# A change to a kernel

A Trainium2 kernel in raw Bass. Each change is traced through the code before it is run; then its result is given, and at the end why.

## The inputs

The reference program's inputs, by name, type and shape:

~~~text
L0_attn_x: float32 [2, 4096, 512]
L0_attn_time_maa_x: float32 [512]
L0_attn_time_maa: float32 [4, 1, 1, 512]
L0_attn_maa_w1: float32 [128, 512]
L0_attn_maa_w2: float32 [4, 32, 512]
L0_attn_decay_w1: float32 [64, 512]
L0_attn_decay_w2: float32 [64, 512]
L0_attn_aaa_w1: float32 [16, 512]
L0_attn_aaa_w2: float32 [16, 512]
L0_attn_kkk_w1: float32 [16, 512]
L0_attn_kkk_w2: float32 [16, 512]
L0_attn_gate_w1: float32 [128, 512]
L0_attn_gate_w2: float32 [128, 512]
L0_attn_ma_w1: float32 [16, 512]
L0_attn_ma_w2: float32 [16, 512]
L0_attn_mk_w1: float32 [16, 512]
L0_attn_mk_w2: float32 [16, 512]
L0_attn_time_decay: float32 [512]
L0_attn_time_faaaa: float32 [512]
L0_attn_time_aaaaa: float32 [512]
L0_attn_time_misc_a: float32 [512]
L0_attn_time_misc_k: float32 [512]
L0_attn_Wr: float32 [512, 512]
L0_attn_Wk: float32 [512, 512]
L0_attn_Wv: float32 [512, 512]
L0_attn_Wo: float32 [512, 512]
L0_attn_ln_w: float32 [512]
L0_attn_ln_b: float32 [512]
L0_ffn_weight_q: int8 [512, 512]
L0_ffn_weight_scale: float32 [512]
L0_ffn_bias: float32 [512]
~~~

## The kernel

This version passes the check below. Parts that the changes do not touch are left out, as marked.

~~~python
from contextlib import ExitStack
import concourse.bass as bass
from concourse import mybir
F32 = mybir.dt.float32
BF16 = mybir.dt.bfloat16
I32 = mybir.dt.int32
ALU = mybir.AluOpType
ACT = mybir.ActivationFunctionType
AX = mybir.AxisListType
P = 128
HS = 32
CHUNK = 32
HALF = CHUNK // 2
TB = 64
DECAY_SCALE = -0.6065306597126334
LN_EPS = 1e-5
GN_EPS = 64e-5
KK_FLOOR = 1e-24
SIG_FLOOR = 2.0 ** -60
SS_SCALE = 2.0 ** 20
LN_SS_SCALE = 20 * 0.6931471805599453
Q_EPS = 1e-6
ROUND = 1.5 * 2.0 ** 23
ONE_WA, ONE_MA, ONE_MK = 80, 112, 48
def count(i, per_tile, k):
    return i * per_tile + k
def rwkv_ffn_kernel(nc, a, out):
    B, T, C = a["x"].shape
    KB = C // P
    QH = P // HS
    NC = TB // CHUNK
    G = KB * B * NC
    GS = KB * B
    TOK = B * TB
    W = KB * TOK
    NT = T // TB
    assert TOK == P and W == 512 and C % P == 0
    with ExitStack() as ctx:
        def sb(name, shape, dt=F32):
            return ctx.enter_context(nc.sbuf_tensor(name, shape, dt))
        def sem(name):
            return ctx.enter_context(nc.semaphore(name))
# ... lines 43 to 53 left out
        AAA, MA, KKK, MK = range(4)
        w_gate2 = sb("w_gate2", [P, C])
        maa_x, faaaa, ln_w, ln_b = (sb(n, [P, KB]) for n in ("maa_x", "faaaa", "ln_w", "ln_b"))
        maa = sb("maa", [P, 4, KB])
        ffn_scale, ffn_bias = sb("ffn_scale", [P, C]), sb("ffn_bias", [P, C])
        ident = sb("ident", [P, P])
# ... lines 60 to 77 left out
        xT = sb("xT", [P, KB, B, TB + 1])
        xx = sb("xx", [P, KB, B, TB])
        mix = xn[:].rearrange("p (k b t) -> p k b t", k=KB, b=B)
        lo = sb("lo", [P, TOK])
        XWA, XK, XV, XRG = range(4)
        xm = [sb(f"xm_{n}", [P, KB, B, TB]) for n in ("wa", "k", "v", "rg")]
        hid = [sb("hid_wa", [P, TOK]), sb("hid_k", [P // 2, TOK]), sb("hid_g", [P, TOK])]
        z = sb("z", [P, W])
        sig = sb("sig", [P, W])
        lnsig = sb("lnsig", [P, W])
        cum = sb("cum", [P, W])
        ga, gma, gmk = sb("ga", [P, W]), sb("gma", [P, W]), sb("gmk", [P, W])
        kraw, kk, sq, rn = (sb(n, [P, W]) for n in ("kraw", "kk", "sq", "rn"))
        kmod = sb("kmod", [P, G, CHUNK])
        kept = sb("kept", [P, W])
# ... lines 93 to 97 left out
        aq = sb("aq", [P, 2, G, CHUNK])
        aq_state = sb("aq_state", [P, 3, G, CHUNK])
        bt, kt = sb("bt", [P, G, CHUNK]), sb("kt", [P, G, CHUNK])
        spare = w_ffn_int[:].rearrange("p k n two -> p (k n two)").bitcast(F32)
        spare_used = [0]
        def in_spare(groups):
            lo_, hi_ = spare_used[0], spare_used[0] + groups * HS
            assert hi_ <= KB * C * 2
            spare_used[0] = hi_
            return spare[:, lo_:hi_].rearrange("p (g t) -> p g t", t=HS)
        vT = sb("vT", [P, G, HS])
        vT_raw = in_spare(G)
        v_sum = sb("v_sum", [P, G])
        qk = in_spare(G)
        qkT = sb("qkT", [P, G, HS])
        rk = sb("rk", [P, G])
        stacked = sb("stacked", [P, 2, G, 2, HS])
        streamed = sb("streamed", [P, 3, 2, G, CHUNK])
        first = sb("first", [P, 6, G, CHUNK])
        pw = sb("pw", [P, G, 2, CHUNK])
        pt = in_spare(G)
        te = in_spare(G)
        km = spare[:, spare_used[0]:spare_used[0] + 3 * G * CHUNK].rearrange("p (j g t) -> p j g t", j=3, t=CHUNK)
        bt2, kt2 = (in_spare(2 * G).rearrange("p (g h) t -> p g h t", h=2) for _ in range(2))
        tx = sb("tx", [P, G, CHUNK])
        rhs_sb = sb("rhs_sb", [P, GS, HS])
        u2 = sb("u2", [P, GS, 2, HS])
        gate = sb("gate", [P, W])
        rkv = sb("rkv", [P, W])
        xres = sb("xres", [P, C])
        y_sb, yc = sb("y_sb", [P, W]), sb("yc", [P, W])
        ysq = sq
        gn_var = sb("gn_var", [P, G])
        gn_rstd = rn
        bn2, mv2, rs2 = sb("bn2", [P, 6]), sb("mv2", [P, 2]), sb("rs2", [P, 2])
        x2n = sb("x2n", [P, C])
        qs = sb("qs", [P, 3])
        q_bf = sb("q_bf", [P, C], BF16)
        qT = sb("qT", [P, KB, TOK], BF16)
        x2b = sb("x2b", [P, C])
        o_sb = sb("o_sb", [P, C])
        fb = [ctx.enter_context(nc.psum_tensor(f"bank{n}", [P, 512], F32)) for n in range(4)]
        bank_a, bank_b = (ctx.enter_context(nc.psum_tensor(f"bank_{n}", [P, 1024], F32)) for n in "ab")
        MIX_BANK = (1, 3, 2, 0)
        (x_loaded, res_loaded, stored, mix_loaded, project_loaded, loaded, zeroed, pool_const, const_done, masks_done,
         ffn_done) = (
            sem(n) for n in ("x_loaded", "res_loaded", "stored", "mix_loaded", "project_loaded", "loaded", "zeroed",
                             "pool_const", "const_done", "masks_done", "ffn_done"))
        (p_xT, p_lo, p_xm, p_hid, p_hg, p_z, p_gates, p_k, p_v, p_r) = (
            sem(f"p_{n}") for n in "xT lo xm hid hg z gates k v r".split())
        (v_st1, v_shift1, v_xx, v_mix, v_xm, v_w, v_cum, v_kk, v_sqT, v_kss, v_ss, v_rn, v_kkn, v_a, v_b,
         v_wm, v_k, v_q) = (
            sem(f"v_{n}") for n in
            "st1 shift1 xx mix xm w cum kk sqT kss ss rn kkn a b wm k q".split())
        (a_xn, a_carry, a_xT, a_lo, a_hid, a_hg, a_z, a_sig, a_a, a_ma, a_mk, a_k, a_sq, a_lnsig, a_p, a_pinv,
         a_lnss, a_rn, a_ew, a_v) = (
            sem(f"a_{n}") for n in
            "xn carry xT lo hid hg z sig a ma mk k sq lnsig p pinv lnss rn ew v".split())
        g_rs1, g_xm, g_keep, g_kp, g_kz, g_kkp = (sem(f"g_{n}") for n in "rs1 xm keep kp kz kkp".split())
        (p_sb, p_sk, p_pw, p_t4, p_t, p_rhs, p_u, p_s, p_g) = (
            sem(f"p_{n}") for n in "sb sk pw t4 t rhs u s g".split())
        (v_vraw, v_vsum, v_vT, v_qkT, v_rk, v_blT, v_klT, v_pm, v_km, v_ptT, v_sums, v_te, v_t4,
         v_teT, v_t, v_rhs, v_state, v_rkv) = (
            sem(f"v_{n}") for n in
            "vraw vsum vT qkT rk blT klT pm km ptT sums te t4 teT t rhs state rkv".split())
        a_pw, a_u, a_y, a_g, a_b2, a_k2, a_vT2 = (sem(f"a_{n}") for n in "pw u y g b2 k2 vT2".split())
        g_qk, g_qkf, g_rkv, g_aqs = (sem(f"g_{n}") for n in "qk qkf rkv aqs".split())
        a_e, a_tx = sem("a_e"), sem("a_tx")
        keys_moved, queries_moved = (sem(f"{n}_moved") for n in ("keys", "queries"))
        p_o, p_qT, p_ffn = (sem(f"p_{n}") for n in "o qT ffn".split())
        (v_ysqT, v_yvar, v_yrs, v_z1, v_yg, v_x2, v_st2, v_x2n, v_qs, v_q1, v_q2, v_ffn) = (
            sem(f"v_{n}") for n in "ysqT yvar yrs z1 yg x2 st2 x2n qs q1 q2 ffn".split())
        a_ysq, a_lnv, a_rstd, a_affine, a_qT = (sem(f"a_{n}") for n in "ysq lnv rstd affine qT".split())
        g_z3, g_rs2, g_x2b, g_out = (sem(f"g_{n}") for n in "z3 rs2 x2b out".split())
        x_tiles = a["x"].rearrange("b (n t) c -> n b t c", t=TB)
        out_tiles = out.rearrange("b (n t) c -> n b t c", t=TB)
        def rows(name):
            return a[name].rearrange("(k p) n -> p k n", p=P)
        R1 = a["decay_w1"].shape[1]
        R2 = a["aaa_w1"].shape[1]
        RG = a["maa_w2"].shape[1]
        LIN = 64
        assert R1 <= LIN and R2 <= 16 and RG == HS
        mix_loads = [(maa_x[:], a["time_maa_x"]), (maa[:], a["time_maa"]), (w_maa1[:], rows("maa_w1"))] + [
            (w_maa2[RG * g:RG * (g + 1), :], a["maa_w2"][g]) for g in range(4)]
        mix_padded_loads = [
            (w_hwa[:, :, 0:R1], rows("decay_w1")),
            (w_hwa[:, :, LIN:LIN + R2], rows("aaa_w1")),
            (w_hwa[:, :, LIN + HS:LIN + HS + R2], rows("ma_w1")),
            (w_hk[:, :, 0:R2], rows("kkk_w1")),
            (w_hk[:, :, HS:HS + R2], rows("mk_w1")),
        ]
        project_loads = [
            (w_k[:], rows("Wk")),
            (w_dec2[0:R1, :], a["decay_w2"]),
            (w_dec2[ONE_WA:ONE_WA + 1, :], a["time_decay"]),
            (w_wa2[LIN:LIN + R2, :], a["aaa_w2"]),
            (w_wa2[ONE_WA:ONE_WA + 1, :], a["time_aaaaa"]),
            (w_wa2[LIN + HS:LIN + HS + R2, :], a["ma_w2"]),
            (w_wa2[ONE_MA:ONE_MA + 1, :], a["time_misc_a"]),
            (w_k2[0:R2, :], a["kkk_w2"]),
# ... lines 199 to 202 left out
        other_loads = [
# ... lines 204 to 207 left out
            (ffn_scale[:], a["weight_scale"].partition_broadcast(P)),
            (ffn_bias[:], a["bias"].partition_broadcast(P)),
            (w_o[:], rows("Wo")),
        ]
        MIX_LOADED = 16 * (len(mix_loads) + len(mix_padded_loads))
        PROJECT_LOADED = 16 * len(project_loads)
        LOADED = 16 * len(other_loads)
        block = ctx.enter_context(nc.Block())
        def quad(h):
            return slice(HS * h, HS * h + HS)
        def two_heads(h):
            return slice(2 * HS * h, 2 * HS * h + 2 * HS)
        def pairs(bank):
            return bank[:].rearrange("p (g j t) -> p g j t", j=2, t=CHUNK)
        RHS, OUT, NEW, SOL = range(4)
        def step_part(part):
            return bank_b[:].rearrange("p (g j t) -> p g j t", j=4, t=CHUNK)[:, :, part, :]
        POWERS = 3
        @block.sync
        def _(sp):
            def load_x(i):
                sp.wait_ge(a_xn, count(i, 1, 0))
                for b in range(B):
                    sp.dma_start(xin[b * TB:(b + 1) * TB, :], x_tiles[i, b]).then_inc(x_loaded, 16)
            def load_residual(m):
                sp.wait_ge(stored, count(m, 32, 0))
                sp.wait_ge(g_x2b, count(m, 1, 0))
                sp.wait_ge(v_x2n, count(m, 1, 0))
                for b in range(B):
                    sp.dma_start(xres[b * TB:(b + 1) * TB, :], x_tiles[m, b]).then_inc(res_loaded, 16)
            def store(m):
                sp.wait_ge(g_out, count(m, 1, 1))
                for b in range(B):
                    sp.dma_start(out_tiles[m, b], o_sb[b * TB:(b + 1) * TB, :]).then_inc(stored, 16)
# ... lines 242 to 255 left out
            def move_queries(m):
                sp.wait_ge(g_aqs, count(m, 1, 1))
                sp.wait_ge(p_rhs, count(m, NC, 0))
                for pair in range(2):
                    sp.dma_start(streamed[P // 2:, :, pair], aq_state[two_heads(pair)]).then_inc(queries_moved, 16)
            def move_keys(m):
                sp.wait_ge(v_km, count(m, 1, 1))
                sp.wait_ge(v_klT, count(m, 1, 1))
                sp.wait_ge(p_rhs, count(m, NC, 0))
                for pair in range(2):
                    sp.dma_start(streamed[:P // 2, :, pair], km[two_heads(pair)]).then_inc(keys_moved, 16)
# ... lines 267 to 287 left out
        def _(pool):
            steps = [0]
            def then(ins):
                steps[0] += 1
                ins.then_inc(pool_const, 1)
                pool.wait_ge(pool_const, steps[0])
            def keep(t, base, per_row, per_col, compare=ALU.is_ge, fill=0.0):
                then(pool.affine_select(out=t, in_=t, compare_op=compare, fill=fill, base=base,
                                        pattern=[[per_col, t.shape[1]]], channel_multiplier=per_row))
# ... lines 297 to 322 left out
            def masks():
# ... lines 324 to 336 left out
                nc.gpsimd.tensor_tensor(ident_half[:], ident32[:, 0:HALF], ident32[:, HALF:],
                                        ALU.add).then_inc(pool_const, 1)
                steps[0] += 1
                pool.wait_ge(pool_const, steps[0])
                nc.gpsimd.tensor_tensor(first[:, 1, :, HALF:], ident_half[:].unsqueeze(1).to_broadcast([P, G, HALF]),
                                        ident_half[:].unsqueeze(1).to_broadcast([P, G, HALF]),
                                        ALU.mult).then_inc(masks_done, 1)
            def by_chunk(t):
                return t[:].rearrange("p (g t) -> p g t", t=CHUNK)
            def mul(out_, in0, in1):
                return nc.gpsimd.tensor_tensor(out_, in0, in1, ALU.mult)
            def add(out_, in0, in1):
                return nc.gpsimd.tensor_tensor(out_, in0, in1, ALU.add)
            def norm_rstd(i):
                pool.wait_ge(v_st1, count(i, 3, 3))
                nc.gpsimd.tensor_tensor(rs1[:, 1:2], rs1[:, 0:1], minus_half[:], ALU.pow).then_inc(g_rs1, 1)
            def mixed_inputs(i, first, last):
                for n in range(first, last + 1):
                    pool.wait_ge(v_xm, count(i, 4, n + 1))
                    add(xm[n][:], xm[n][:], xT[:, :, :, 1:]).then_inc(g_xm, 1)
            def kept_keys(i):
                pool.wait_ge(v_k, count(i, 1, 0))
                pool.wait_ge(a_a, count(i, 1, 1))
                pool.wait_ge(a_ma, count(i, 1, 1))
                mul(kept[:], ga[:], gma[:]).then_inc(g_keep, 1)
            def keys_undecayed(i):
                pool.wait_ge(a_pinv, count(i, 1, 1))
                pool.wait_ge(a_k, count(i, 1, 1))
                mul(kmod[:], by_chunk(kraw), pinv[:, :, 1:]).then_inc(g_kp, 1)
            def removals_undecayed(i):
                pool.wait_ge(a_pinv, count(i, 1, 1))
                pool.wait_ge(v_kkn, count(i, 1, 1))
                mul(kkp[:], by_chunk(kk), pinv[:, :, 1:]).then_inc(g_kkp, 1)
            def keys_weighted(i):
                pool.wait_ge(g_kp, count(i, 1, 1))
                pool.wait_ge(a_ew, count(i, 1, 1))
                mul(kmod[:], kmod[:], by_chunk(z)).then_inc(g_kz, 1)
            def bonus(m):
                pool.wait_ge(v_q, count(m, 1, 1))
                pool.wait_ge(v_k, count(m, 1, 1))
                mul(qk, aq[:, 1], kt[:]).then_inc(g_qk, 1)
            def weighted_bonus(m):
                pool.wait_ge(v_qkT, count(m, 1, 1))
                by_block = qkT[:].rearrange("p (k n) t -> p k n t", k=KB)
                mul(by_block, by_block, faaaa_T[:].unsqueeze(2).to_broadcast([P, KB, B * NC, HS])).then_inc(g_qkf, 1)
            def bonus_values(m):
                pool.wait_ge(v_rk, count(m, 1, 1))
                mul(qkT[:], vT_raw, rk[:].unsqueeze(2).to_broadcast([P, G, HS])).then_inc(g_rkv, 1)
            def state_queries(m):
                pool.wait_ge(v_q, count(m, 1, 1))
                pool.wait_ge(queries_moved, count(m, 32, 0))
                whole = pinv[:, :, 0:1]
                mul(aq_state[:, 0:2], aq[:], whole.unsqueeze(1).to_broadcast([P, 2, G, CHUNK]))
                mul(aq_state[:, 2], ident32[:].unsqueeze(1).to_broadcast([P, G, HS]),
                    whole.to_broadcast([P, G, HS])).then_inc(g_aqs, 1)
            def add_bonus(n):
                pool.wait_ge(a_affine, count(n, 1, 1))
                add(yc[:], yc[:], rkv[:]).then_inc(g_z3, 1)
            def norm2_rstd(n):
                pool.wait_ge(v_st2, count(n, 3, 3))
                nc.gpsimd.tensor_tensor(rs2[:, 1:2], rs2[:, 0:1], minus_half[:], ALU.pow).then_inc(g_rs2, 1)
            def residual_bias(n):
                pool.wait_ge(v_x2, count(n, 1, 1))
                add(x2b[:], xres[:], ffn_bias[:]).then_inc(g_x2b, 1)
            def finish_rows(n):
                pool.wait_ge(g_x2b, count(n, 1, 1))
                pool.wait_ge(v_ffn, count(n, 1, 1))
                add(o_sb[:], o_sb[:], x2b[:]).then_inc(g_out, 1)
            def tile_step(i, mix=True, project=True, solve=True, finish=True):
                j, m, n = i + 1, i - 1, i - 2
# ... lines 407 to 427 left out
                if mix:
                    mixed_inputs(j, XWA, XWA)
                    mixed_inputs(j, XK, XK)
                    mixed_inputs(j, XV, XV)
                    mixed_inputs(j, XRG, XRG)
                if finish:
                    finish_rows(n)
            constants()
            tile_step(-1, project=False, solve=False, finish=False)
            masks()
            tile_step(0, solve=False, finish=False)
            pool.wait_ge(masks_done, 1)
            pool.wait_ge(loaded, LOADED)
            pool.wait_ge(ffn_done, 2)
            tile_step(1, finish=False)
            for i in range(2, NT - 1):
                tile_step(i)
            tile_step(NT - 1, mix=False)
            tile_step(NT, mix=False, project=False)
            tile_step(NT + 1, mix=False, project=False, solve=False)
        @block.scalar
        def _(act):
            def run(out_, in_, func, **kw):
                return nc.scalar.activation(out_, in_, func, **kw)
            def normalised(i):
                act.wait_ge(v_shift1, count(i, 1, 1))
                act.wait_ge(p_lo, count(i, 1, 0))
                run(xn[:], xin[:], ACT.Identity, scale=rs1[:, 1:2], bias=shift1[:]).then_inc(a_xn, 1)
            def front_transposed(i):
                act.wait_ge(g_xm, count(i, 4, 0))
                act.wait_ge(v_mix, count(i, 1, 0))
                run(xT[:, :, :, 0:1], xT[:, :, :, TB:TB + 1], ACT.Copy).then_inc(a_carry, 1)
                act.wait_ge(a_carry, count(i, 1, 1))
                act.wait_ge(p_xT, count(i, 1, 1))
                run(xT[:, :, :, 1:], fb[3][:].rearrange("p (k b t) -> p k b t", k=KB, b=B),
                    ACT.Copy).then_inc(a_xT, 1)
            def low_rank(i):
                act.wait_ge(p_lo, count(i, 1, 1))
                run(lo[:], fb[3][:, 0:TOK], ACT.Tanh).then_inc(a_lo, 1)
            def hidden(i, n):
                act.wait_ge(p_hid, count(i, 2, n + 1))
                if n == 0:
                    run(hid[0][0:LIN, :], fb[3][0:LIN, 0:TOK], ACT.Tanh)
                    run(hid[0][LIN:, :], fb[3][LIN:, 0:TOK], ACT.Identity, bias=one_wa[LIN:, :]).then_inc(a_hid, 1)
                else:
                    run(hid[1][0:HS, :], fb[2][0:HS, 0:TOK], ACT.Tanh)
                    run(hid[1][HS:, :], fb[2][HS:LIN, 0:TOK], ACT.Identity, bias=one_k[HS:LIN, :]).then_inc(a_hid, 1)
            def gate_hidden(i):
                act.wait_ge(p_hg, count(i, 1, 1))
                act.wait_ge(p_g, count(i, 1, 0))
                run(hid[2][:], fb[1][:, 0:TOK], ACT.Tanh).then_inc(a_hg, 1)
            def keys(i):
                act.wait_ge(p_k, count(i, 1, 1))
                act.wait_ge(g_kp, count(i, 1, 0))
                run(kraw[:], fb[0][:], ACT.Copy, scale=-1.0).then_inc(a_k, 1)
            def decay_raw(i):
                act.wait_ge(p_z, count(i, 1, 1))
                run(z[:], fb[0][:], ACT.Copy).then_inc(a_z, 1)
            def decay_gate(i):
                act.wait_ge(p_z, count(i, 1, 1))
                run(sig[:], fb[0][:], ACT.Sigmoid).then_inc(a_sig, 1)
            def squares(i):
                act.wait_ge(v_kk, count(i, 1, 1))
                act.wait_ge(v_sqT, count(i, 1, 0))
                if i >= 2:
                    act.wait_ge(v_ysqT, count(i - 2, 1, 1))
                run(sq[:], kk[:], ACT.Square).then_inc(a_sq, 1)
            def a_gate(i):
                act.wait_ge(p_gates, count(i, 1, 1))
                act.wait_ge(v_b, count(i, 1, 0))
                run(ga[:], fb[0][:], ACT.Sigmoid, scale=-1.0).then_inc(a_a, 1)
            def ma_gate(i):
                act.wait_ge(p_gates, count(i, 1, 1))
                run(gma[:], fb[2][:], ACT.Sigmoid, scale=-1.0).then_inc(a_ma, 1)
            def mk_gate(i):
                act.wait_ge(p_gates, count(i, 1, 1))
                run(gmk[:], fb[3][:], ACT.Sigmoid).then_inc(a_mk, 1)
            def log_sigmoid(i):
                act.wait_ge(a_sig, count(i, 1, 1))
                act.wait_ge(v_w, count(i, 1, 0))
                run(lnsig[:], sig[:], ACT.Ln, bias=sig_floor[:]).then_inc(a_lnsig, 1)
            def log_squares(i):
                act.wait_ge(v_ss, count(i, 1, 1))
                run(kss[:], kss[:], ACT.Ln, scale=SS_SCALE).then_inc(a_lnss, 1)
            def key_deviation(i):
                act.wait_ge(a_lnss, count(i, 1, 1))
                run(kss[:], kss[:], ACT.Exp, scale=-0.5, bias=ss_shift[:]).then_inc(a_rn, 1)
            def exponentials(i):
                act.wait_ge(v_cum, count(i, 1, 1))
                cum_c = cum[:].rearrange("p (g t) -> p g t", t=CHUNK)
                act.wait_ge(g_aqs, count(i, 1, 0))
                run(pinv[:, :, 0:CHUNK], cum_c, ACT.Exp, scale=DECAY_SCALE).then_inc(a_pinv, 1)
                run(pdec[:, :, 0:CHUNK], cum_c, ACT.Exp, scale=-DECAY_SCALE).then_inc(a_p, 1)
            def key_decay(i):
                act.wait_ge(v_wm, count(i, 1, 1))
                run(z[:], z[:], ACT.Exp).then_inc(a_ew, 1)
            def values(i):
                act.wait_ge(p_v, count(i, 1, 1))
                act.wait_ge(v_vraw, count(i, 1, 0))
                run(val[:], fb[1][:], ACT.Copy).then_inc(a_v, 1)
            def power(m, k):
                act.wait_ge(p_pw, count(m, POWERS, k + 1))
                run(pw[:, :, 0, :], pairs(bank_a)[:, :, 0, :], ACT.Copy).then_inc(a_pw, 1)
            def crossing(m):
                act.wait_ge(v_pm, count(m, 1, 1))
                act.wait_ge(v_sums, count(m, POWERS, 0))
                run(first[:, 1, :, 0:HALF], pairs(bank_a)[:, :, 0, HALF:], ACT.Identity,
                    scale=mask_half[:, 0:1]).then_inc(a_e, 1)
            def inverse_blocks(m):
                act.wait_ge(v_t4, count(m, 1, 1))
                act.wait_ge(p_u, count(m, NC, 0))
                for a in range(2):
                    c = slice(a * HALF, (a + 1) * HALF)
                    ins = run(tx[:, :, c], pw[:, :, 1, HALF:], ACT.Identity, scale=mask_half[:, a * HALF:a * HALF + 1])
                ins.then_inc(a_tx, 1)
            def by_parity(out_, in_):
                run(out_[:, :, 0, :], in_, ACT.Identity, scale=parity[:, 0:1])
                return run(out_[:, :, 1, :], in_, ACT.Identity, scale=parity[:, 1:2])
            def solution(m, c):
                act.wait_ge(p_u, count(m, NC, c + 1))
                by_parity(u2, step_part(SOL)).then_inc(a_u, 1)
            def removal_pairs(m):
                act.wait_ge(v_b, count(m, 1, 1))
                act.wait_ge(p_sb, count(m, 1, 0))
                act.wait_ge(keys_moved, count(m, 32, 0))
                by_parity(bt2, bt[:]).then_inc(a_b2, 1)
            def key_pairs(m):
                act.wait_ge(v_k, count(m, 1, 1))
                act.wait_ge(p_sk, count(m, 1, 0))
                by_parity(kt2, kt[:]).then_inc(a_k2, 1)
            def value_pairs(m):
                act.wait_ge(v_vT, count(m, 1, 1))
                act.wait_ge(p_rhs, count(m, NC, 0))
                for pair in range(2):
                    for h in range(2):
                        ins = run(stacked[:P // 2, pair, :, h, :], vT[two_heads(pair)], ACT.Identity,
                                  scale=parity[two_heads(pair), h:h + 1])
                ins.then_inc(a_vT2, 1)
            def outputs(m, c):
                act.wait_ge(v_state, count(m, NC, c + 2))
                act.wait_ge(v_z1, count(m, 1, 0))
                run(y_sb[:].rearrange("p (g c t) -> p g c t", c=NC, t=CHUNK)[:, :, c, :],
                    step_part(OUT), ACT.Copy).then_inc(a_y, 1)
            def output_gate(m):
                act.wait_ge(p_g, count(m, 1, 1))
                act.wait_ge(v_yg, count(m, 1, 0))
                run(gate[:], fb[2][:], ACT.Copy).then_inc(a_g, 1)
            def squared_heads(n):
                act.wait_ge(a_y, count(n, NC, NC))
                act.wait_ge(v_ysqT, count(n, 1, 0))
                act.wait_ge(v_sqT, min(count(n + 1, 1, 1), NT))
                run(ysq[:], y_sb[:], ACT.Square).then_inc(a_ysq, 1)
            def exp_tables():
                nc.scalar.preload_act_table_set("natural_log_exp_and_others")
            def log_variance(n):
                act.wait_ge(v_yvar, count(n, 1, 1))
                run(gn_var[:], gn_var[:], ACT.Ln, scale=1.0 / HS, bias=gn_eps[:]).then_inc(a_lnv, 1)
            def inverse_deviation(n):
                act.wait_ge(a_lnv, count(n, 1, 1))
                run(gn_var[:], gn_var[:], ACT.Exp, scale=-0.5).then_inc(a_rstd, 1)
            def head_affine(n):
                act.wait_ge(v_z1, count(n, 1, 1))
                for k in range(KB):
                    c = slice(k * TOK, (k + 1) * TOK)
                    ins = run(yc[:, c], yc[:, c], ACT.Identity, scale=ln_w[:, k:k + 1], bias=ln_b[:, k:k + 1])
                ins.then_inc(a_affine, 1)
            def quantised(n):
                act.wait_ge(p_qT, count(n, 1, 1))
                run(qT[:], fb[1][:].bitcast(BF16)[:, 0:W].rearrange("p (k t) -> p k t", k=KB),
                    ACT.Copy).then_inc(a_qT, 1)
            def tile_step(i, mix=True, project=True, solve=True, finish=True):
# ... lines 599 to 620 left out
                if project:
                    decay_raw(i)
                    decay_gate(i)
                if solve:
                    power(m, 1)
                if finish:
                    head_affine(n)
                if solve:
                    value_pairs(m)
                if project:
                    log_sigmoid(i)
                if mix:
                    normalised(j)
                if solve:
                    power(m, 2)
                if project:
                    values(i)
                if mix:
                    front_transposed(j)
                if project:
                    log_squares(i)
                    exp_tables()
                    key_decay(i)
                    key_deviation(i)
                    exponentials(i)
                if mix:
                    low_rank(j)
                if solve:
                    inverse_blocks(m)
                    solution(m, 0)
                    output_gate(m)
                if project:
                    gate_hidden(i)
                if finish:
                    quantised(n)
                if mix:
                    hidden(j, 0)
                    hidden(j, 1)
                if solve:
                    outputs(m, 0)
            act.wait_ge(const_done, 1)
            tile_step(-1, project=False, solve=False, finish=False)
            tile_step(0, solve=False, finish=False)
            act.wait_ge(ffn_done, 1)
            tile_step(1, finish=False)
            for i in range(2, NT - 1):
                tile_step(i)
            tile_step(NT - 1, mix=False)
            tile_step(NT, mix=False, project=False)
            tile_step(NT + 1, mix=False, project=False, solve=False)
        @block.vector
        def _(dve):
            V = nc.vector
            def tt(out_, in0, in1, op):
                return V.tensor_tensor(out_, in0, in1, op)
            def by_chunk(t):
                return t[:].rearrange("p (g t) -> p g t", t=CHUNK)
            def norm_input(i):
                dve.wait_ge(x_loaded, count(i, 32, 32))
                V.bn_stats(bn1[:], xin[:]).then_inc(v_st1, 1)
            def norm_moments(i):
                dve.wait_ge(v_st1, count(i, 3, 1))
                V.memset(rs1[:], 0.0)
                V.bn_aggr(mv1[:], bn1[:]).then_inc(v_st1, 1)
            def norm_variance(i):
                dve.wait_ge(v_st1, count(i, 3, 2))
                V.tensor_scalar(rs1[:, 0:1], mv1[:, 1:2], LN_EPS, None, ALU.add).then_inc(v_st1, 1)
            def norm_shift(i):
                dve.wait_ge(g_rs1, count(i, 1, 1))
                dve.wait_ge(a_xn, count(i, 1, 0))
                V.scalar_tensor_tensor(shift1[:], mv1[:, 0:1], -1.0, rs1[:, 1:2], ALU.mult,
                                       ALU.mult).then_inc(v_shift1, 1)
            def shift_difference(i):
                dve.wait_ge(a_xT, count(i, 1, 1))
                tt(xx[:], xT[:, :, :, 0:TB], xT[:, :, :, 1:], ALU.subtract).then_inc(v_xx, 1)
            def shift_mix(i):
                dve.wait_ge(v_xx, count(i, 1, 1))
                for k in range(KB):
                    ins = V.scalar_tensor_tensor(mix[:, k], xx[:, k], maa_x[:, k:k + 1], xT[:, k, :, 1:],
                                                 ALU.mult, ALU.add)
                ins.then_inc(v_mix, 1)
            def mixed_inputs(i, first, last):
                for n in range(first, last + 1):
                    dve.wait_ge(p_xm, count(i, 1, 1))
                    g = (1, 2, 3, 0)[n]
                    bank = fb[MIX_BANK[n]]
                    for k in range(KB):
                        ins = V.scalar_tensor_tensor(
                            xm[n][:, k], bank[:, k * TOK:(k + 1) * TOK].rearrange("p (b t) -> p b t", b=B),
                            maa[:, g, k:k + 1], xx[:, k], ALU.add, ALU.mult)
                    ins.then_inc(v_xm, 1)
            def removal_keys(i):
                dve.wait_ge(p_gates, count(i, 1, 1))
                dve.wait_ge(a_k, count(i, 1, 1))
                tt(kk[:], fb[1][:], kraw[:], ALU.subtract).then_inc(v_kk, 1)
            def decay_sums(i):
                dve.wait_ge(a_sig, count(i, 1, 1))
                V.tensor_tensor_scan(cum[:, ::-1], chunk_reset[:], sig[:, ::-1], 0.0, ALU.mult,
                                     ALU.add).then_inc(v_cum, 1)
            def squares_turned(i):
                dve.wait_ge(a_sq, count(i, 1, 1))
                V.transpose(by_chunk(rn), by_chunk(sq)).then_inc(v_sqT, 1)
            def squares_summed(i):
                dve.wait_ge(v_sqT, count(i, 1, 1))
                V.tensor_reduce(kss[:], by_chunk(rn), AX.X, ALU.add).then_inc(v_kss, 1)
            def squares_floored(i):
                dve.wait_ge(v_kss, count(i, 1, 1))
                V.tensor_scalar(kss[:], kss[:], KK_FLOOR, None, ALU.max).then_inc(v_ss, 1)
            def decay_floor(i):
                dve.wait_ge(a_lnsig, count(i, 1, 1))
                dve.wait_ge(a_z, count(i, 1, 1))
                tt(z[:], z[:], lnsig[:], ALU.min).then_inc(v_w, 1)
            def key_decay(i):
                dve.wait_ge(v_w, count(i, 1, 1))
                dve.wait_ge(a_mk, count(i, 1, 1))
                V.scalar_tensor_tensor(z[:], z[:], -0.5, gmk[:], ALU.add, ALU.mult).then_inc(v_wm, 1)
            def key_norm_spread(i):
                dve.wait_ge(a_rn, count(i, 1, 1))
                V.transpose(by_chunk(rn), kss[:].unsqueeze(2).to_broadcast([P, G, CHUNK])).then_inc(v_rn, 1)
            def removal_directions(i):
                dve.wait_ge(v_rn, count(i, 1, 1))
                tt(kk[:], kk[:], rn[:], ALU.mult).then_inc(v_kkn, 1)
            def removals_undecayed(i):
                dve.wait_ge(a_a, count(i, 1, 1))
                dve.wait_ge(g_kkp, count(i, 1, 1))
                V.scalar_tensor_tensor(bt[:], by_chunk(ga), -1.0, kkp[:], ALU.add, ALU.mult).then_inc(v_b, 1)
            def keys_undecayed(i):
                dve.wait_ge(g_keep, count(i, 1, 1))
                dve.wait_ge(g_kz, count(i, 1, 1))
                dve.wait_ge(g_qk, count(i, 1, 0))
                V.scalar_tensor_tensor(kt[:], by_chunk(kept), -1.0, kmod[:], ALU.add, ALU.mult).then_inc(v_k, 1)
            def removals_decayed(i):
                dve.wait_ge(v_kkn, count(i, 1, 1))
                dve.wait_ge(a_p, count(i, 1, 1))
                dve.wait_ge(p_sk, count(i, 1, 0))
                dve.wait_ge(g_aqs, count(i, 1, 0))
                tt(aq[:, 0], by_chunk(kk), pdec[:, :, 0:CHUNK], ALU.mult).then_inc(v_a, 1)
            def queries_decayed(i):
                dve.wait_ge(p_r, count(i, 1, 1))
                dve.wait_ge(a_p, count(i, 1, 1))
                dve.wait_ge(p_sk, count(i, 1, 0))
                dve.wait_ge(g_aqs, count(i, 1, 0))
                dve.wait_ge(g_qk, count(i, 1, 0))
                tt(aq[:, 1], by_chunk(fb[2]), pdec[:, :, 1:], ALU.mult).then_inc(v_q, 1)
            def values_turned(m):
                dve.wait_ge(a_v, count(m, 1, 1))
                V.transpose(vT_raw, by_chunk(val)).then_inc(v_vraw, 1)
            def values_summed(m):
                dve.wait_ge(v_vraw, count(m, 1, 1))
                V.tensor_reduce(v_sum[:], vT_raw, AX.X, ALU.add).then_inc(v_vsum, 1)
            def values_centred(m):
                dve.wait_ge(v_vsum, count(m, 1, 1))
                dve.wait_ge(a_vT2, count(m, 1, 0))
                V.scalar_tensor_tensor(vT[:], v_sum[:].unsqueeze(2).to_broadcast([P, G, HS]), -1.0 / HS, vT_raw,
                                       ALU.mult, ALU.add).then_inc(v_vT, 1)
            def keys_turned(m):
                dve.wait_ge(v_k, count(m, 1, 1))
                dve.wait_ge(p_sk, count(m, 1, 1))
                dve.wait_ge(keys_moved, count(m, 32, 0))
                V.transpose(km[:, 2], kt[:]).then_inc(v_klT, 1)
            def removals_turned(m):
                dve.wait_ge(v_b, count(m, 1, 1))
                dve.wait_ge(p_sb, count(m, 1, 1))
                V.transpose(first[:, 3 + 2 * (m % 2)], bt[:]).then_inc(v_blT, 1)
            def scores_b(m):
                dve.wait_ge(p_sb, count(m, 1, 1))
                own = 2 + 2 * (m % 2)
                tt(first[:, 0:own + 1:own].rearrange("p j g t -> p g j t"), pairs(bank_a), mask_b[:].unsqueeze(1).to_broadcast([P, G, 2, CHUNK]),
                   ALU.mult).then_inc(v_pm, 1)
            def scores_turned(m):
                dve.wait_ge(v_pm, count(m, 1, 1))
                V.transpose(pt, first[:, 0]).then_inc(v_ptT, 1)
            def scores_k(m):
                dve.wait_ge(p_sk, count(m, 1, 1))
                dve.wait_ge(keys_moved, count(m, 32, 0))
                tt(km[:, 0:2].rearrange("p j g t -> p g j t"), pairs(bank_b), mask_k[:].unsqueeze(1).to_broadcast([P, G, 2, CHUNK]),
                   ALU.mult).then_inc(v_km, 1)
            def power(m, k):
                dve.wait_ge(p_pw, count(m, POWERS, k + 1))
                dve.wait_ge(a_pw, count(m, POWERS, k + 1))
                V.transpose(pt, pairs(bank_a)[:, :, 0, :]).then_inc(v_ptT, 1)
                before = first[:, 1] if k == 0 else pw[:, :, 1, :]
                tt(pw[:, :, 1, :], pairs(bank_a)[:, :, 1, :], before, ALU.add).then_inc(v_sums, 1)
            def half_inverse(m):
                dve.wait_ge(p_t4, count(m, 1, 1))
                tt(te[:, :, HALF:], bank_a[:, 0:G * CHUNK].rearrange("p (g t) -> p g t", t=CHUNK)[:, :, 0:HALF],
                   pw[:, :, 1, 0:HALF], ALU.add).then_inc(v_te, 1)
                tt(pw[:, :, 1, HALF:], bank_a[:, 0:G * CHUNK].rearrange("p (g t) -> p g t", t=CHUNK)[:, :, HALF:],
                   pw[:, :, 1, HALF:], ALU.add).then_inc(v_t4, 1)
            def half_turned(m):
                dve.wait_ge(v_te, count(m, 1, 1))
                V.transpose(pt, te).then_inc(v_teT, 1)
            def inverse(m):
                dve.wait_ge(p_t, count(m, 1, 1))
                dve.wait_ge(a_tx, count(m, 1, 1))
                tt(tx[:, :, HALF:], bank_a[:, 0:G * HALF].rearrange("p (g t) -> p g t", t=HALF), tx[:, :, HALF:],
                   ALU.add).then_inc(v_t, 1)
            def right_hand_sides(m, c):
                dve.wait_ge(p_rhs, count(m, NC, c + 1))
                V.transpose(rhs_sb[:], step_part(RHS)).then_inc(v_rhs, 1)
            def update_state(m, c):
                dve.wait_ge(p_s, count(m, NC, c + 1))
                for h in range(QH):
                    to = stacked[quad(2 + h % 2), h // 2, :, h % 2, :].rearrange("p (g c) t -> p g c t", c=NC)
                    ins = V.transpose(to[:, :, 1 - c, :], step_part(NEW)[quad(h)])
                ins.then_inc(v_state, 1)
            def bonus_sums(m):
                dve.wait_ge(g_qkf, count(m, 1, 1))
                V.tensor_reduce(rk[:], qkT[:], AX.X, ALU.add).then_inc(v_rk, 1)
            def bonus_rows(m):
                dve.wait_ge(g_qk, count(m, 1, 1))
                V.transpose(qkT[:], qk).then_inc(v_qkT, 1)
            def bonus(m):
                dve.wait_ge(g_rkv, count(m, 1, 1))
                dve.wait_ge(g_z3, count(m, 1, 0))
                V.transpose(by_chunk(rkv), qkT[:]).then_inc(v_rkv, 1)
            def heads_turned(n):
                dve.wait_ge(a_ysq, count(n, 1, 1))
                V.transpose(by_chunk(gn_rstd), by_chunk(ysq)).then_inc(v_ysqT, 1)
            def head_variance(n):
                dve.wait_ge(v_ysqT, count(n, 1, 1))
                V.tensor_reduce(gn_var[:], by_chunk(gn_rstd), AX.X, ALU.add).then_inc(v_yvar, 1)
            def deviation_spread(n):
                dve.wait_ge(a_rstd, count(n, 1, 1))
                V.transpose(by_chunk(gn_rstd), gn_var[:].unsqueeze(2).to_broadcast([P, G, CHUNK])).then_inc(v_yrs, 1)
            def head_norm(n):
                dve.wait_ge(v_yrs, count(n, 1, 1))
                tt(yc[:], y_sb[:], gn_rstd[:], ALU.mult).then_inc(v_z1, 1)
            def gate_heads(n):
                dve.wait_ge(g_z3, count(n, 1, 1))
                dve.wait_ge(a_g, count(n, 1, 1))
                tt(yc[:], yc[:], gate[:], ALU.mult).then_inc(v_yg, 1)
            def residual(n):
                dve.wait_ge(p_o, count(n, 1, 1))
                dve.wait_ge(res_loaded, count(n, 32, 32))
                tt(xres[:], fb[0][:], xres[:], ALU.add).then_inc(v_x2, 1)
            def residual_stats(n):
                dve.wait_ge(v_x2, count(n, 1, 1))
                V.bn_stats(bn2[:], xres[:]).then_inc(v_st2, 1)
            def residual_moments(n):
                dve.wait_ge(v_st2, count(n, 3, 1))
                V.memset(rs2[:], 0.0)
                V.bn_aggr(mv2[:], bn2[:]).then_inc(v_st2, 1)
            def residual_variance(n):
                dve.wait_ge(v_st2, count(n, 3, 2))
                V.tensor_scalar(rs2[:, 0:1], mv2[:, 1:2], LN_EPS, None, ALU.add).then_inc(v_st2, 1)
            def second_norm(n):
                dve.wait_ge(g_rs2, count(n, 1, 1))
                V.tensor_scalar(x2n[:], xres[:], mv2[:, 0:1], rs2[:, 1:2], ALU.subtract, ALU.mult).then_inc(v_x2n, 1)
            def row_maximum(n):
                dve.wait_ge(v_x2n, count(n, 1, 1))
                V.tensor_reduce(qs[:, 0:1], x2n[:], AX.X, ALU.max, apply_absolute_value=True).then_inc(v_qs, 1)
            def row_scale(n):
                dve.wait_ge(v_qs, count(n, 3, 1))
                V.tensor_scalar(qs[:, 1:2], qs[:, 0:1], Q_EPS, 1.0 / 127.0, ALU.max, ALU.mult).then_inc(v_qs, 1)
            def row_inverse(n):
                dve.wait_ge(v_qs, count(n, 3, 2))
                V.reciprocal(qs[:, 2:3], qs[:, 1:2]).then_inc(v_qs, 1)
            def scaled_rows(n):
                dve.wait_ge(v_qs, count(n, 3, 3))
                V.tensor_scalar(x2n[:], x2n[:], qs[:, 2:3], ROUND, ALU.mult, ALU.add).then_inc(v_q1, 1)
            def quantised_rows(n):
                dve.wait_ge(v_q1, count(n, 1, 1))
                V.tensor_scalar(q_bf[:], x2n[:], ROUND, 127.0, ALU.subtract, ALU.min).then_inc(v_q2, 1)
            def feed_forward(n):
                dve.wait_ge(p_ffn, count(n, 1, 1))
                V.scalar_tensor_tensor(o_sb[:], fb[1][:], qs[:, 1:2], ffn_scale[:], ALU.mult,
                                       ALU.mult).then_inc(v_ffn, 1)
            def tile_step(i, mix=True, project=True, solve=True, finish=True):
                j, m, n = i + 1, i - 1, i - 2
# ... lines 891 to 965 left out
                if mix:
                    mixed_inputs(j, XWA, XWA)
                    mixed_inputs(j, XK, XK)
                    mixed_inputs(j, XV, XV)
                if solve:
                    bonus(m)
                if mix:
                    mixed_inputs(j, XRG, XRG)
                if project:
                    removals_undecayed(i)
# ... lines 976 to 995 left out
        def _(pe):
            mm = nc.tensor.matmul
            def full(bank, weights, x, blocks, n=TOK):
                for o in blocks:
                    for k in range(KB):
                        ins = mm(bank[:, o * n:(o + 1) * n], weights[:, k, o * P:(o + 1) * P],
                                 x[:, k].rearrange("p b t -> p (b t)"), start=(k == 0), stop=(k == KB - 1))
                return ins
            def second(bank, weights, hidden, blocks):
                for o in blocks:
                    ins = mm(bank[:, o * TOK:(o + 1) * TOK], weights[:, o * P:(o + 1) * P], hidden[:],
                             start=True, stop=True)
                return ins
            def systems(groups):
                return [(n, g, quad(h)) for n, g in groups for h in range(QH)]
            ALL = systems([(g, g) for g in range(G)])
            def head_pairs(groups):
                return [(n, g, two_heads(h)) for n, g in groups for h in range(QH // 2)]
            def step_systems(c):
                return systems([(j, j * NC + c) for j in range(GS)])
            def step_pairs(c):
                return head_pairs([(j, j * NC + c) for j in range(GS)])
            def both(t):
                return t.rearrange("p h t -> p (h t)")
            def transposed_input(i):
                pe.wait_ge(a_xn, count(i, 1, 1))
                pe.wait_ge(a_mk, count(i, 1, 0))
                for k in range(KB):
                    ins = nc.tensor.transpose(fb[3][:, k * TOK:(k + 1) * TOK], xn[:, k * P:(k + 1) * P], ident[:])
                ins.then_inc(p_xT, 1)
            def low_rank(i):
                pe.wait_ge(v_mix, count(i, 1, 1))
                full(fb[3], w_maa1, mix, [0]).then_inc(p_lo, 1)
            def mixed_inputs(i):
                pe.wait_ge(a_lo, count(i, 1, 1))
                pe.wait_ge(a_hg, count(i, 1, 0))
                pe.wait_ge(v_q, count(i, 1, 0))
                pe.wait_ge(a_sig, count(i, 1, 0))
                if i >= 2:
                    pe.wait_ge(a_g, count(i - 2, 1, 1))
                if i >= 3:
                    pe.wait_ge(v_x2, count(i - 3, 1, 1))
                for o in range(KB):
                    for n in (XWA, XK, XV, XRG):
                        g = quad((1, 2, 3, 0)[n])
                        ins = mm(fb[MIX_BANK[n]][:, o * TOK:(o + 1) * TOK], w_maa2[g, o * P:(o + 1) * P], lo[g, :],
                                 start=True, stop=True)
                ins.then_inc(p_xm, 1)
            def hidden(i, n):
                x, w = ((xm[XWA], w_hwa), (xm[XK], w_hk))[n]
                pe.wait_ge(g_xm, count(i, 4, n + 1))
                pe.wait_ge(v_xm, count(i, 4, n + 2))
                full(fb[(3, 2)[n]], w, x, [0]).then_inc(p_hid, 1)
            def keys(i, blocks):
                if blocks[0] == 0:
                    pe.wait_ge(g_xm, count(i, 4, XK + 1))
                    pe.wait_ge(v_xm, count(i, 4, XRG + 1))
                ins = full(fb[0], w_k, xm[XK], blocks)
                if blocks[-1] == KB - 1:
                    ins.then_inc(p_k, 1)
            def gates(i):
# ... lines 1057 to 1061 left out
                for o in range(KB):
                    for n in (AAA, MA, KKK, MK):
                        bank = fb[(0, 2, 1, 3)[n]]
                        rows_ = quad((2, 3, 0, 1)[n])
                        w, h = ((w_wa2, hid[0]), (w_wa2, hid[0]), (w_k2, hid[1]), (w_k2, hid[1]))[n]
                        ins = mm(bank[:, o * TOK:(o + 1) * TOK], w[rows_, o * P:(o + 1) * P], h[rows_, :],
                                 start=True, stop=True)
                ins.then_inc(p_gates, 1)
            def decay_gate(i):
                pe.wait_ge(a_a, count(i, 1, 1))
                second(fb[0], w_dec2, hid[0], range(KB)).then_inc(p_z, 1)
            def queries(i, blocks):
                if blocks[0] == 0:
                    pe.wait_ge(g_xm, count(i, 4, XRG + 1))
                    pe.wait_ge(a_ma, count(i, 1, 1))
                ins = full(fb[2], w_r, xm[XRG], blocks)
                if blocks[-1] == KB - 1:
                    ins.then_inc(p_r, 1)
            def gate_hidden(i):
                pe.wait_ge(a_v, count(i, 1, 1))
                full(fb[1], w_gate1, xm[XRG], [0]).then_inc(p_hg, 1)
            def values(i, blocks):
                if blocks[0] == 0:
                    pe.wait_ge(g_xm, count(i, 4, XV + 1))
                    pe.wait_ge(v_kk, count(i, 1, 1))
                ins = full(fb[1], w_v, xm[XV], blocks)
                if blocks[-1] == KB - 1:
                    ins.then_inc(p_v, 1)
            def output_gate(m):
                pe.wait_ge(a_hg, count(m, 1, 1))
                pe.wait_ge(v_q, min(count(m + 1, 1, 1), NT))
                second(fb[2], w_gate2, hid[2], range(KB)).then_inc(p_g, 1)
            def scores(bank, keys_):
                for n, g, q in head_pairs([(g, g) for g in range(G)]):
                    ins = mm(bank[q, 64 * n:64 * n + 64], both(keys_[q, g]),
                             aq[q, :, g], start=True, stop=True)
                return ins
            def scores_b(m):
                pe.wait_ge(v_q, count(m, 1, 1))
                pe.wait_ge(a_b2, count(m, 1, 1))
                pe.wait_ge(v_t, count(m, 1, 0))
                scores(bank_a, bt2).then_inc(p_sb, 1)
            def scores_k(m):
                pe.wait_ge(a_k2, count(m, 1, 1))
                pe.wait_ge(a_y, count(m, NC, 0))
                scores(bank_b, kt2).then_inc(p_sk, 1)
            def power(m, k):
                if k == 0:
                    pe.wait_ge(a_e, count(m, 1, 1))
                else:
                    pe.wait_ge(v_sums, count(m, POWERS, k))
# ... lines 1113 to 1117 left out
            def half_inverse(m):
                pe.wait_ge(v_sums, count(m, POWERS, POWERS))
                pe.wait_ge(v_ptT, count(m, POWERS + 1, POWERS + 1))
                for n, g, q in ALL:
                    ins = mm(bank_a[q, CHUNK * n:CHUNK * (n + 1)], pt[q, g, :], pw[q, g, 1, :], start=True, stop=True)
                ins.then_inc(p_t4, 1)
            def inverse(m):
                pe.wait_ge(v_teT, count(m, 1, 1))
                pe.wait_ge(v_t4, count(m, 1, 1))
                for n, g, q in ALL:
                    ins = mm(bank_a[q, HALF * n:HALF * (n + 1)], pt[q, g, :], pw[q, g, 1, HALF:], start=True, stop=True)
                ins.then_inc(p_t, 1)
            def from_values_and_state(m, c):
                bank = bank_b
                if c == 0:
                    pe.wait_ge(a_vT2, count(m, 1, 1))
# ... lines 1134 to 1138 left out
                for j in range(GS):
                    g = j * NC + c
                    for pair in range(2):
                        ins = mm(bank[two_heads(pair), 4 * CHUNK * j:4 * CHUNK * j + 3 * CHUNK],
                                 both(stacked[:, pair, g]), streamed[:, :, pair, g],
                                 start=(j % 4 == 0), stop=False, skip_group_check=True)
                ins.then_inc(p_rhs, 1)
            def solve_step(m, c):
                bank = bank_b
                pe.wait_ge(v_t, count(m, 1, 1))
                pe.wait_ge(v_rhs, count(m, NC, c + 1))
                for j, g, q in step_systems(c):
                    ins = mm(bank[q, 4 * CHUNK * j + 3 * CHUNK:4 * CHUNK * (j + 1)], tx[q, g, :], rhs_sb[q, j, :],
                             start=False, stop=True, skip_group_check=True)
                ins.then_inc(p_u, 1)
# ... lines 1154 to 1164 left out
            def project_out(n, blocks):
# ... lines 1166 to 1170 left out
                if blocks[-1] == KB - 1:
                    ins.then_inc(p_o, 1)
            def quantised(n):
                pe.wait_ge(v_q2, count(n, 1, 1))
                pe.wait_ge(v_xm, min(count(n + 3, 4, XWA + 1), 4 * NT))
                pe.wait_ge(a_hg, min(count(n + 2, 1, 1), NT))
                for k in range(KB):
                    ins = nc.tensor.transpose(fb[1][:].bitcast(BF16)[:, k * TOK:(k + 1) * TOK],
                                              q_bf[:, k * P:(k + 1) * P], ident_bf[:])
                ins.then_inc(p_qT, 1)
            def feed_forward(n):
                pe.wait_ge(a_qT, count(n, 1, 1))
                for k in range(KB):
                    ins = mm(fb[1][:], qT[:, k, :], w_ffn[:, k, :], start=(k == 0), stop=(k == KB - 1))
                ins.then_inc(p_ffn, 1)
# ... lines 1186 to 1265 left out
def kernel(**inputs):
# ... lines 1267 to 1269 left out
    def turned(v):
        return np.ascontiguousarray(np.asarray(v).T)
    def by_channel(v):
        v = np.asarray(v)
        v = v.reshape(*v.shape[:-1], v.shape[-1] // P, P)
        return np.ascontiguousarray(np.moveaxis(v, -1, 0))
# ... lines 1276 to 1290 left out
    for n, v in laid.items():
        arrays[f"in_{n}"] = v
        args[n] = nc.dram_tensor(f"in_{n}", v.shape, mybir.dt.from_np(v.dtype), kind="ExternalInput").ap()
    out = nc.dram_tensor("out", laid["x"].shape, F32, kind="ExternalOutput").ap()
# ... lines 1295 to 1298 left out
~~~

## The check

Each version is built for the chip and then run in the instruction-level simulator with its race detector on. The run must end, and the outputs must be finite and agree with the reference within bounds. A version can fail by a data race, a semaphore race, a deadlock, NaN or inf, wrong values, a read of memory that it has not written, or a refusal by the build. The simulator fills memory that was never written with NaN and refuses most reads of bytes that still belong to an earlier tile. The race detector takes semaphore waits and drains, with what follows from them, as order. Queue order serves between TensorE's matmuls and transposes, except in the row-tile case below; on another engine it does not order a compute instruction's write after an earlier compute instruction's read, whatever the distance. It also counts as data races, when nothing orders them, two engines on one PSUM bank and 32-partition quadrant, reads included; two matmuls from different row tiles of one tiling mode into one bank and quadrant; and two Pool instructions in which different Q7 cores both read or both write the same 16 partitions, the cores being counted from each operand's start partition. A wait on an engine's compute instruction covers its earlier compute instructions. Most reads of SBUF or PSUM bytes last written under another tensor's name are refused, padding included.

## Change 1, to the kernel above

~~~diff
--- before.py
+++ after.py
@@ -128,7 +128,7 @@
         y_sb, yc = sb("y_sb", [P, W]), sb("yc", [P, W])
         ysq = sq
         gn_var = sb("gn_var", [P, G])
-        gn_rstd = rn
+        gn_rstd = yc
         bn2, mv2, rs2 = sb("bn2", [P, 6]), sb("mv2", [P, 2]), sb("rs2", [P, 2])
         x2n = sb("x2n", [P, C])
         qs = sb("qs", [P, 3])
@@ -162,7 +162,7 @@
             "vraw vsum vT qkT rk blT klT pm km ptT sums te t4 teT t rhs state rkv".split())
         a_pw, a_u, a_y, a_g, a_b2, a_k2, a_vT2 = (sem(f"a_{n}") for n in "pw u y g b2 k2 vT2".split())
         g_qk, g_qkf, g_rkv, g_aqs = (sem(f"g_{n}") for n in "qk qkf rkv aqs".split())
-        a_e, a_tx = sem("a_e"), sem("a_tx")
+        a_e, a_tx, a_xm = sem("a_e"), sem("a_tx"), sem("a_xm")
         keys_moved, queries_moved = (sem(f"{n}_moved") for n in ("keys", "queries"))
         p_o, p_qT, p_ffn = (sem(f"p_{n}") for n in "o qT ffn".split())
         (v_ysqT, v_yvar, v_yrs, v_z1, v_yg, v_x2, v_st2, v_x2n, v_qs, v_q1, v_q2, v_ffn) = (
@@ -464,6 +464,14 @@
             def low_rank(i):
                 act.wait_ge(p_lo, count(i, 1, 1))
                 run(lo[:], fb[3][:, 0:TOK], ACT.Tanh).then_inc(a_lo, 1)
+            def mixed_bias(i, n):
+                act.wait_ge(p_xm, count(i, 1, 1))
+                g = (1, 2, 3, 0)[n]
+                bank = fb[MIX_BANK[n]]
+                for k in range(KB):
+                    c = slice(k * TOK, (k + 1) * TOK)
+                    ins = run(bank[:, c], bank[:, c], ACT.Identity, bias=maa[:, g, k:k + 1])
+                ins.then_inc(a_xm, 1)
             def hidden(i, n):
                 act.wait_ge(p_hid, count(i, 2, n + 1))
                 if n == 0:
@@ -651,6 +659,11 @@
                     output_gate(m)
                 if project:
                     gate_hidden(i)
+                if mix:
+                    mixed_bias(j, XWA)
+                    mixed_bias(j, XK)
+                    mixed_bias(j, XV)
+                    mixed_bias(j, XRG)
                 if finish:
                     quantised(n)
                 if mix:
@@ -701,14 +714,9 @@
                 ins.then_inc(v_mix, 1)
             def mixed_inputs(i, first, last):
                 for n in range(first, last + 1):
-                    dve.wait_ge(p_xm, count(i, 1, 1))
-                    g = (1, 2, 3, 0)[n]
+                    dve.wait_ge(a_xm, count(i, 4, n + 1))
                     bank = fb[MIX_BANK[n]]
-                    for k in range(KB):
-                        ins = V.scalar_tensor_tensor(
-                            xm[n][:, k], bank[:, k * TOK:(k + 1) * TOK].rearrange("p (b t) -> p b t", b=B),
-                            maa[:, g, k:k + 1], xx[:, k], ALU.add, ALU.mult)
-                    ins.then_inc(v_xm, 1)
+                    tt(xm[n][:], bank[:].rearrange("p (k b t) -> p k b t", k=KB, b=B), xx[:], ALU.mult).then_inc(v_xm, 1)
             def removal_keys(i):
                 dve.wait_ge(p_gates, count(i, 1, 1))
                 dve.wait_ge(a_k, count(i, 1, 1))
@@ -836,6 +844,7 @@
                 V.transpose(by_chunk(rkv), qkT[:]).then_inc(v_rkv, 1)
             def heads_turned(n):
                 dve.wait_ge(a_ysq, count(n, 1, 1))
+                dve.wait_ge(p_o, count(n, 1, 0))
                 V.transpose(by_chunk(gn_rstd), by_chunk(ysq)).then_inc(v_ysqT, 1)
             def head_variance(n):
                 dve.wait_ge(v_ysqT, count(n, 1, 1))
~~~

### Trace

1. The diff in order.
   - `gn_rstd = yc` replaces `rn`; both are [P, W] F32.
   - A new semaphore `a_xm` is added.
   - A new ACT function `mixed_bias` reads and writes `fb[MIX_BANK[n]]` (banks 1, 3, 2, 0) and reads `maa`.
   - ACT gets four calls, after `gate_hidden(i)` and before `quantised(n)`.
   - DVE `mixed_inputs` waits on `a_xm` instead of `p_xm`, and becomes one `tensor_tensor` multiply per bank.
   - `heads_turned` gains `dve.wait_ge(p_o, count(n, 1, 0))`.

2. Arithmetic of the mix. Before, `(bank + maa[:, g, k]) * xx[:, k]`. Now ACT Identity gives `1 * bank + bias` with bias `maa[:, g, k:k+1]`, and DVE multiplies by `xx`. `g = (1, 2, 3, 0)[n]` is unchanged. With W = 512 and TOK = 128, KB is 4 and B is 2, so the four slices 0:128 to 384:512 cover the bank. The view `p (k b t)` matches `xx` and `xm[n]`, each [P, 4, 2, 64]. The values are the same up to fp32 rounding.

3. Operand legality. ACT may read and write PSUM with a 4-byte dtype, and all four tensors `fb` are F32. The bias is a [P, 1] SBUF operand. The DVE multiply has one PSUM input and one SBUF input, so the Trainium skill's PSUM page limit of one PSUM tensor input holds. Three free dims already occur in `shift_difference`. Input and output of the ACT run are the same elements, so no overlap is shifted.

4. Is `maa` loaded before ACT reads it? It shares `mix_loaded` with `maa_x`, `w_maa1` and `w_maa2`. ACT waits `p_xm`, which follows PE's use of `w_maa1` and `w_maa2` and DVE's `v_mix`, which used `maa_x`. The `mix_loaded` waits are on left-out lines. Those consumers precede `p_xm`, though, and with one shared semaphore only the full count shows any of these loads has landed. ACT inherits that order through `p_xm`.

5. Counts on `a_xm`. ACT calls XWA, XK, XV, XRG = 0, 1, 2, 3. For j = 0 the increments reach 1, 2, 3, 4 and DVE waits 1, 2, 3, 4. For j = 5 DVE waits 21 to 24. For the last, j = NT-1, in step NT-2, it waits up to 4·NT. Mix runs in steps -1 to NT-2, so each j occurs once. One engine increments, in the order waited. The printed lists hold 131 semaphores; one more makes 132, and no earlier `a_` name is `xm`.

6. Does ACT's write follow all earlier users of the bank? PE's `mixed_inputs(j)` waits `a_lo(j)`, `a_hg` at j (gate_hidden(j-1)), `v_q` at j, `a_sig` at j, `a_g(j-2)` and `v_x2(j-3)`. Earlier ACT reads: bank 3 in `low_rank(j)` is covered by `a_lo`, bank 1 in `gate_hidden` by `a_hg`, bank 2 in `output_gate(m)` by `a_g` (j-2 = m), and bank 0 in `decay_gate` by `a_sig`. So ACT's own write-after-read goes through `p_xm` and does not lean on queue order. DVE reads of bank 2 and bank 0 are covered by `v_q` and `v_x2`. Any access PE's write already had to follow is behind ACT's too.

7. Can a later PE write meet the ACT rewrite? `hidden(j,0)` writes bank 3 after `v_xm` ≥ 4j+2. DVE's second increment followed `a_xm` ≥ 4j+2, which is the bank 3 bias. `hidden(j,1)` writes bank 2 after 4j+3, the XV bias. `keys(j)` writes bank 0 after 4j+4. `quantised(n)` writes bank 1 after `count(n+3, 4, 1)`, and n+3 = j, so the XWA bias is done. Anything ordered after a DVE bank read is ordered after the ACT write that read waited for.

8. Could ACT and DVE be on one bank at once? While DVE reads bank 1, ACT may be on banks 3, 2 or 0. DVE reads each only after its `a_xm` count, and ACT does not return to it before PE writes again. Across all four quadrants, no shared bank remains unordered.

9. Do the new waits make a cycle? In step i, DVE's `mixed_inputs(j)` now needs ACT to reach `mixed_bias(j)`, behind `inverse_blocks(m)`, `solution(m, 0)`, `output_gate(m)` and `gate_hidden(i)`. But `p_xm(j)` already required `a_hg` = i+1, which is `gate_hidden(i)` itself, so that dependence existed. In the other direction ACT stops at `p_xm(j)`. The next ACT item, `quantised(n)`, already needed `p_qT(n)`, hence `v_xm` ≥ 4j+1, hence `p_xm(j)`. In step -1, without finish, the next item is `hidden(0, 0)`, which needs `p_hid` and so `p_xm(0)`. The last four-count, for j = NT-1, is the same. No new edge points backward. Placing the biases after `quantised(n)` would have closed a loop; they stand before it.

10. The removed DVE wait on `p_xm` is implied: each `a_xm` increment follows ACT's wait on it. `xx` is written by DVE in `shift_difference` and used by `shift_mix`, whose `v_mix` leads through `p_lo`, `a_lo`, `p_xm` and `a_xm` back to DVE, so its read is covered. `v_xm` still comes once per n.

11. `yc` as scratch. Order within n: `heads_turned` writes yc, `head_variance` reads it after `v_ysqT`, `deviation_spread` rewrites it after `a_rstd`, `head_norm` does yc = y_sb · yc after `v_yrs`. Is the rewrite ordered after `head_variance`'s read? `v_yvar` → `a_lnv` → `a_rstd`: yes. `head_norm` is elementwise in place, each element read before its result is written. The first tile's transpose fills all [P, 512], so nothing unwritten is read.

12. Previous users of `yc` at `heads_turned(n)`, beside the four of step 11 for n-1: ACT `head_affine(n-1)`, Pool `add_bonus(n-1)`, DVE `gate_heads(n-1)`, PE `project_out(n-1)`. The wait is `p_o` ≥ n, which says project_out(n-1) is complete. The body of `project_out` is partly left out, but `gate_heads` produces its input, and reaching `gate_heads(n-1)` required `g_z3` and through it `a_affine`. For n = 0 the wait is 0 and nobody has used yc. For n = 1 it is 1.

13. Can that wait hang? PE `mixed_inputs(i)` in step i-1 waits `v_x2(i-3)` = `v_x2(n-1)`, so `residual(n-1)`, itself waiting for `p_o` ≥ n, stands before DVE's mixing in step i-1. The `heads_turned(n)` call is in the left-out part of `tile_step`, as are the last steps' orders; its argument is the finish tile of step i, a step after `residual(n-1)`. The wait is then already met.

14. `rn` loses its second user, and no wait was removed with it. `sq` still serves as `ysq`, with `squares(i)` waiting `v_ysqT(i-2)` and `squared_heads(n)` waiting `v_sqT(n+1)`.

15. Weighing. No fault was found. The riskiest new access is ACT's in-place write of banks 1, 3, 2 and 0 between the matmul and the DVE read. It is closed by `act.wait_ge(p_xm, count(i, 1, 1))` before and `dve.wait_ge(a_xm, count(i, 4, n + 1))` after, with PE's `v_xm` waits behind that. For `yc`, the closing line is `dve.wait_ge(p_o, count(n, 1, 0))`. The forecast is a pass; the left-out orders in `tile_step` are the remaining doubt.

Verdict before the run: it passes the check (chance of passing: 92 in 100).

### Result

The version passed the check.

## Why change 1 passed

A near version was refused by the build:

~~~text
AssertionError: ran out of SBUF while allocating tensor o_sb (dt.float32[128, 512]); need 2048B, have 736B (base=228608, top=229344)
  line 1295, in kernel: rwkv_ffn_kernel(nc, args, out)
  line 138, in rwkv_ffn_kernel: o_sb = sb("o_sb", [P, C])
  line 40, in sb: return ctx.enter_context(nc.sbuf_tensor(name, shape, dt))
~~~

From that version to this one (the hunks that bear on the fault; one other is left out):

~~~diff
--- before.py
+++ after.py
@@ -129,5 +129,5 @@
         ysq = sq
         gn_var = sb("gn_var", [P, G])
-        gn_rstd = sb("gn_rstd", [P, W])
+        gn_rstd = yc
         bn2, mv2, rs2 = sb("bn2", [P, 6]), sb("mv2", [P, 2]), sb("rs2", [P, 2])
         x2n = sb("x2n", [P, C])
@@ -465,4 +465,12 @@
                 act.wait_ge(p_lo, count(i, 1, 1))
                 run(lo[:], fb[3][:, 0:TOK], ACT.Tanh).then_inc(a_lo, 1)
+            def mixed_bias(i, n):
+                act.wait_ge(p_xm, count(i, 1, 1))
+                g = (1, 2, 3, 0)[n]
+                bank = fb[MIX_BANK[n]]
+                for k in range(KB):
+                    c = slice(k * TOK, (k + 1) * TOK)
+                    ins = run(bank[:, c], bank[:, c], ACT.Identity, bias=maa[:, g, k:k + 1])
+                ins.then_inc(a_xm, 1)
             def hidden(i, n):
                 act.wait_ge(p_hid, count(i, 2, n + 1))
@@ -652,4 +660,9 @@
                 if project:
                     gate_hidden(i)
+                if mix:
+                    mixed_bias(j, XWA)
+                    mixed_bias(j, XK)
+                    mixed_bias(j, XV)
+                    mixed_bias(j, XRG)
                 if finish:
                     quantised(n)
@@ -702,12 +715,7 @@
             def mixed_inputs(i, first, last):
                 for n in range(first, last + 1):
-                    dve.wait_ge(p_xm, count(i, 1, 1))
-                    g = (1, 2, 3, 0)[n]
+                    dve.wait_ge(a_xm, count(i, 4, n + 1))
                     bank = fb[MIX_BANK[n]]
-                    for k in range(KB):
-                        ins = V.scalar_tensor_tensor(
-                            xm[n][:, k], bank[:, k * TOK:(k + 1) * TOK].rearrange("p (b t) -> p b t", b=B),
-                            maa[:, g, k:k + 1], xx[:, k], ALU.add, ALU.mult)
-                    ins.then_inc(v_xm, 1)
+                    tt(xm[n][:], bank[:].rearrange("p (k b t) -> p k b t", k=KB, b=B), xx[:], ALU.mult).then_inc(v_xm, 1)
             def removal_keys(i):
                 dve.wait_ge(p_gates, count(i, 1, 1))
@@ -837,4 +845,5 @@
             def heads_turned(n):
                 dve.wait_ge(a_ysq, count(n, 1, 1))
+                dve.wait_ge(p_o, count(n, 1, 0))
                 V.transpose(by_chunk(gn_rstd), by_chunk(ysq)).then_inc(v_ysqT, 1)
             def head_variance(n):
~~~

The easiest place to break is the aliasing `gn_rstd = yc`, because `yc` now holds the transposed squares before it holds the normalised output. In one tile the order is closed. `head_variance` reads and increments `v_yvar`; `log_variance` and `inverse_deviation` lead to `a_rstd`; only then does `deviation_spread` overwrite. `head_norm` waits on `v_yrs` and works element by element in place. Across tiles, `dve.wait_ge(p_o, count(n, 1, 0))` places the first write after the previous `project_out`. `gate_heads` had already waited on `g_z3`, which follows `a_affine`.

The near version gave `gn_rstd` its own [P, W] tensor of 512 × 4 = 2048 bytes per partition. Its allocation of `o_sb` found 736 bytes where 2048 were needed, so the build refused it. Without that tensor the base there is 228608 − 2048 = 226560, and `o_sb` ends at 228608 with 736 bytes left. The limit comes from the message. The message says nothing about the `a_xm` lines.

Those lines hold by the code: ACT rewrites each bank after `act.wait_ge(p_xm, count(i, 1, 1))`, and DVE reads it after `dve.wait_ge(a_xm, count(i, 4, n + 1))`. The rule for banks, two engines on one bank and quadrant must be ordered, is stated by the check and by the Trainium skill's PSUM page.

On a chip. No chip run of this version is shown, and a pass in the simulator leaves that open.

The trace in hindsight. The forecast was right. Steps 6 to 9 decide the bank rewrite, and steps 11 and 12 the reuse of `yc`. Recounted: 131 semaphores printed, 132 after the change; `a_xm` waits 21 to 24 for j = 5. The trace never noted that a separate `gn_rstd` would not fit.

Step 4 rested on unseen `mix_loaded` waits, step 12 partly on the body of `project_out`, and step 13 on the unseen place of `heads_turned` and on the last steps, where no mixing backs its argument. The pass settles in the simulator that these give no race or hang. It does not show whether the added `p_o` wait is needed: `residual` waits on `p_o` on the same engine, so the order likely stood already. A version without it was not run.

To carry over. When a scratch tensor is aliased onto a live buffer to save SBUF, follow the buffer through one tile and check that its first write waits for the previous tile's last reader. When an engine is put between a matmul and its PSUM reader, check the waits on both sides of it and its place in that engine's queue.
